# A change to a kernel

A Trainium2 kernel in raw Bass. Each change is traced through the code before it is run; then its result is given, and at the end why.

## The inputs

From the reference program:

~~~python
kernel_name = 'mk_perceiver_d2_seqx_r4_5e82a1'
~~~

The reference program's inputs, by name, type and shape:

~~~text
x: float32 [32, 32, 256]
ctx_1024: float32 [32, 257, 256]
L0_xattn_W: float32 [256, 256]
L0_xattn_b: float32 [256]
L0_attn_w_attn: float32 [256, 768]
L0_attn_b_attn: float32 [768]
L0_attn_w_proj: float32 [256, 256]
L0_attn_b_proj: float32 [256]
L0_ffn_gate_w: float32 [16, 256]
L0_ffn_Wg: float32 [16, 1024, 256]
L0_ffn_Wu: float32 [16, 1024, 256]
L0_ffn_Wd: float32 [16, 256, 1024]
L0_ffn_Sg: float32 [512, 256]
L0_ffn_Su: float32 [512, 256]
L0_ffn_Sd: float32 [256, 512]
L1_xattn_Wq: float32 [256, 512]
L1_xattn_Wk: float32 [256, 512]
L1_xattn_Wv: float32 [256, 512]
L1_xattn_Wo: float32 [512, 256]
L1_xattn_bo: float32 [256]
L1_attn_Wq: float32 [256, 256]
L1_attn_Wk: float32 [256, 256]
L1_attn_Wv: float32 [256, 256]
L1_attn_Wo: float32 [256, 256]
L1_ffn_rW1: float32 [256, 512]
L1_ffn_rb1: float32 [512]
L1_ffn_rW2: float32 [512, 4]
L1_ffn_rb2: float32 [4]
L1_ffn_We1: float32 [4, 256, 1024]
L1_ffn_be1: float32 [4, 1024]
L1_ffn_We2: float32 [4, 1024, 256]
L1_ffn_be2: float32 [4, 256]
~~~

## The kernel

This version passes the check below. Parts that the changes do not touch are left out, as marked.

~~~python
from contextlib import ExitStack
import concourse.bass as bass
import numpy as np
from concourse import mybir
F32 = mybir.dt.float32
F32R = mybir.dt.float32r
U32 = mybir.dt.uint32
ALU = mybir.AluOpType
ACT = mybir.ActivationFunctionType
AX_X = mybir.AxisListType.X
B, L, D = 32, 32, 256
NK = 257
P = 128
T = B * L
G = T // P
BG = P // L
DT = D // P
H, HD = 16, 16
HPT = P // HD
QH = P // L
# ... lines 21 to 23 left out
XH, XD = 8, 64
XI = XH * XD
E1, I1 = 4, 1024
RH = 512
HALF = T // 2
NEG = -1.0e30
EPS = 1e-5
C_ID, C_CAUSAL, C_HEAD, C_BATCH, C_INV, C_COS, C_SIN, C_TRI, C_END = np.cumsum(
    [0, P, L, HPT, BG, L, L, L, E1 * E1]).tolist()
K_B, K_BQ, K_BK, K_RB1, K_BE1, K_END = np.cumsum([0, DT, DT, DT, RH // P, E1 * I1 // P]).tolist()
R_B, R_BV, R_BP, R_BO, R_RB2, R_BE2, R_END = np.cumsum([0, D, D, D, D, E1, E1 * D]).tolist()
def sort_steps(n):
    p = 1
    while p < n:
        k = p
        while k >= 1:
            yield p, k
            k //= 2
        p *= 2
def build(nc, a, out, stop=None):
    with ExitStack() as ctx:
        def sb(name, shape, dt=F32):
            return ctx.enter_context(nc.sbuf_tensor(name, shape, dt))
        def sem(name):
            return ctx.enter_context(nc.semaphore(name))
        bank = [ctx.enter_context(nc.psum_tensor(f"bank{i}", [P, 512], F32)) for i in range(8)]
        x = sb("x", [P, G, D])
        z = sb("z", [P, G, D])
        zT = sb("zT", [P, DT, T])
        const = sb("const", [P, C_END])
        bcol = sb("bcol", [P, K_END])
# ... lines 55 to 63 left out
        small = sb("small", [P, 1024])
# ... lines 65 to 74 left out
        def area(off, *dims):
            return shaped(arena[:, off:off + int(np.prod(dims))], dims)
# ... lines 77 to 86 left out
        ident = const[:, C_ID:C_ID + P]
# ... lines 88 to 96 left out
        def link(eng, ins):
            name, s = ("dve", dve_chain) if eng is nc.vector else ("act", act_chain)
            chain[name] += 1
            ins.then_inc(s, 1)
            eng.wait_ge(s, chain[name])
        def dve_layernorm(k):
# ... lines 103 to 111 left out
            dve.tensor_scalar(veps[:, :], mv[:, :, 1], EPS, None, ALU.add).then_inc(ln_var, 1)
            dve.wait_ge(ln_std, k + 1)
            link(dve, dve.reciprocal(rstd[:, :], std[:, :]))
            for g in range(G):
                dve.tensor_scalar(z[:, g, :], x[:, g, :], mv[:, g, 0:1], rstd[:, g:g + 1],
                                  ALU.subtract, ALU.mult).then_inc(ln_z, 1)
# ... lines 118 to 123 left out
        def act_layernorm(k):
# ... lines 125 to 127 left out
            for j in (0, 2):
                act.wait_ge(ln_turned, 4 * k + j + 1)
                act.activation(zT[:, :, 256 * j:256 * j + 256],
                               bank[j][:, :].rearrange("p (k t) -> p k t", k=DT),
                               ACT.Copy).then_inc(ln_zT_act, 1)
# ... lines 133 to 147 left out
        def staggered(n, *steps):
            for t in range(n + len(steps) - 1):
                for lag, step in reversed(list(enumerate(steps))):
                    if step is not None and 0 <= t - lag < n:
                        step(t - lag)
# ... lines 153 to 159 left out
        keys_loaded = {k: [sem(f"{n}_keys_loaded{s}") for s in range(2)] for k, n in ((0, "a"), (3, "d"))}
        rows_loaded = {k: [sem(f"{n}_rows_loaded{s}") for s in range(2)] for k, n in ((0, "a"), (3, "d"))}
# ... lines 162 to 172 left out
        a_zw, a_zw_out, a_zb, a_zb_out = sem("a_zw"), sem("a_zw_out"), sem("a_zb"), sem("a_zb_out")
        a_s, a_nbias, a_exp, a_edged, a_turn, a_turned = (
            sem("a_s"), sem("a_nbias"), sem("a_exp"), sem("a_edged"), sem("a_turn"), sem("a_turned"))
        a_av, a_norm, a_attturn, a_attturned, a_y, a_x = (
            sem("a_av"), sem("a_norm"), sem("a_attturn"), sem("a_attturned"), sem("a_y"), sem("a_x"))
        def sp_context(sp, k, keys_used, rows_used, per_group):
            for g in range(G):
# ... lines 180 to 182 left out
                sp.dma_start(ringT[s], ctxT_v[g].rearrange("p (k b n) -> p k b n", k=DT, b=BG)).then_inc(keys_loaded[k][s], 16)
                if g >= 2:
                    sp.wait_ge(rows_used, per_group[1] * (g - 1))
                sp.dma_start(ringN[s], ctx_v[g].rearrange("p (b k d) -> p b k d", b=BG, k=2)).then_inc(rows_loaded[k][s], 16)
                if k == 0:
                    dst, src = ringL[s][0:BG, 0:D], last_v[g * BG:g * BG + BG, :]
                else:
                    dst, src = ringL[s][0:1, :].rearrange("o (b d) -> o b d", b=BG), last_v[None, g * BG:g * BG + BG, :]
                sp.dma_start(dst, src).then_inc(rows_loaded[k][s], 16)
        def sp_stage_a(sp):
            sp_context(sp, 0, a_s, a_av, (1, 1))
        def pe_stage_a(pe):
# ... lines 195 to 208 left out
            def scores(g):
                pe.wait_ge(keys_loaded[0][g % 2], 16 * (g // 2 + 1))
                if g >= 2:
                    pe.wait_ge(a_exp, g - 1)
                for b in range(BG):
                    c = g * P + b * L
                    for k in range(DT):
                        i = pe.matmul(bank[g % 2][b * L:b * L + L, 0:NK], zwT[:, k, c:c + L],
                                      ringT[g % 2][:, k, b, :], start=(k == 0), stop=(k == DT - 1))
                i.then_inc(a_s, 1)
            def turn_p(g):
# ... lines 220 to 225 left out
                pe.transpose(bk[0:BG, 2 * P:3 * P], a_edge[g % 2], ident).then_inc(a_turn, 1)
            def values(g):
# ... lines 228 to 231 left out
                o, pT = bank[4 + g % 2], a_pT[g % 2]
# ... lines 233 to 238 left out
            def turn_att(g):
# ... lines 240 to 243 left out
                pe.transpose(bank[6][:, P:2 * P], a_att[g % 2][:, P:2 * P], ident).then_inc(a_attturn, 1)
            def project(g):
# ... lines 246 to 254 left out
        def act_stage_a(act):
            for j in range(4):
                act.wait_ge(a_zw, j + 1)
                m, n = j // 2, j % 2
                act.activation(zwT[:, m, n * 512:n * 512 + 512], bank[4 + j][:, :], ACT.Copy).then_inc(a_zw_out, 1)
            def exps(g):
                act.wait_ge(a_nbias, g + 1)
                if g >= 2:
                    act.wait_ge(a_turn, g - 1)
                act.activation(a_p[g % 2], bank[g % 2][:, 0:NK], ACT.Exp, bias=a_nb[:, g:g + 1],
                               accum_out=a_sum[:, g:g + 1]).then_inc(a_exp, 1)
            def turned_p(g):
# ... lines 267 to 269 left out
                act.activation(a_pT[g % 2][:, 0:2 * P], bank[2 + g % 2][:, 0:2 * P], ACT.Copy)
                act.activation(a_pT[g % 2][0:BG, 2 * P:3 * P], bank[2 + g % 2][0:BG, 2 * P:3 * P],
                               ACT.Copy).then_inc(a_turned, 1)
            def turned_att(g):
# ... lines 274 to 276 left out
                act.activation(a_attT[g % 2], bank[6][:, 0:D], ACT.Copy).then_inc(a_attturned, 1)
            staggered(G, exps, turned_p, None, turned_att)
        def dve_stage_a(dve):
# ... lines 280 to 282 left out
            def maxima(g):
                dve.wait_ge(a_s, g + 1)
                c = slice(g, g + 1)
                link(dve, dve.tensor_reduce(a_max[:, c], bank[g % 2][:, 0:NK], AX_X, ALU.max))
                link(dve, dve.tensor_tensor(a_top[:, c], a_max[:, c], zb[:, c], ALU.add))
                dve.tensor_tensor(a_nb[:, c], zb[:, c], a_top[:, c], ALU.subtract).then_inc(a_nbias, 1)
            def edges(g):
                dve.wait_ge(a_exp, g + 1)
                dve.reciprocal(a_inv[:, g:g + 1], a_sum[:, g:g + 1])
                dve.tensor_scalar(a_edge[g % 2], const[:, C_BATCH:C_BATCH + BG], a_p[g % 2][:, NK - 1:NK], None,
                                  ALU.mult).then_inc(a_edged, 1)
            def normalize(g):
                dve.wait_ge(a_av, g + 1)
                dve.wait_ge(a_edged, g + 1)
                if g >= 2:
                    dve.wait_ge(a_attturn, g - 1)
                dve.tensor_scalar(a_att[g % 2], bank[4 + g % 2][:, 0:D], a_inv[:, g:g + 1], None,
                                  ALU.mult).then_inc(a_norm, 1)
            def residual(g):
                dve.wait_ge(a_y, g + 1)
                dve.scalar_tensor_tensor(out=x[:, g, :], in0=bank[7][:, 0:D], scalar=0.0, in1=x[:, g, :],
                                         op0=ALU.max, op1=ALU.add).then_inc(a_x, 1)
            def maxima_edges(g):
                maxima(g)
# ... lines 307 to 343 stand in the diff
                for kk in range(DT):
                    i = pe.matmul(o, zT[:, kk, g * P:g * P + P], w(2)[:, kk, :], start=(kk == 0),
                                  stop=(kk == DT - 1 and k == 4))
# ... lines 347 to 556 stand in the diff
        def w_e(j):
            return w_even[:, j * DT * D:(j + 1) * DT * D].rearrange("p (k n) -> p k n", k=DT)
        we = [[area(6144 * s, DT, I0), area(6144 * s + 2048, DT, I0), area(6144 * s + 4096, I0 // P, D)]
              for s in range(3)]
        c_gate = w_even[:, 3072:3072 + DT * E0].rearrange("p (k n) -> p k n", k=DT)
        c_sg, c_su = (w_even[:, j * 1024:(j + 1) * 1024].rearrange("p (k n) -> p k n", k=DT) for j in range(2))
        c_sd = w_even[:, 2048:3072].rearrange("p (k n) -> p k n", k=IS // P)
        c_sT = area(18432, IS // P, T)
        c_tmp = [area(22528 + 512 * s, 512) for s in range(2)]
        c_sc = area(23552, T // 2)[0:32 + E0, :]
        c_val = area(24064, C0)[0:32 + E0, :]
# ... lines 568 to 580 left out
        c_m, c_r = small[:, 0:G], small[:, 8:16]
        we_loaded = [sem(f"we_loaded{s}") for s in range(3)]
        z_stored, acc_stored, acc_back = sem("z_stored"), sem("acc_stored"), sem("acc_back")
        c_logit, c_sub, c_exp, c_prob, c_scT, c_sc_out = (
            sem("c_logit"), sem("c_sub"), sem("c_exp"), sem("c_prob"), sem("c_scT"), sem("c_sc_out"))
        c_sgu, c_sgel, c_sh, c_sy, c_sx = sem("c_sgu"), sem("c_sgel"), sem("c_sh"), sem("c_sy"), sem("c_sx")
        c_top, c_topT, c_pick = sem("c_top"), sem("c_topT"), sem("c_pick")
        c_got = [sem(f"c_got{s}") for s in range(E0 // 4)]
        c_xt, c_xt_out, c_gu, c_gel, c_hm = sem("c_xt"), sem("c_xt_out"), sem("c_gu"), sem("c_gel"), sem("c_hm")
        c_ht, c_hT_act, c_hT_dve, c_down, c_eo_out, c_added = (
            sem("c_ht"), sem("c_hT_act"), sem("c_hT_dve"), sem("c_down"), sem("c_eo_out"), sem("c_added"))
        N_TOP = 3 * (C0 // 8) + 2
        def sp_stage_c(sp):
            sp.wait_ge(ln_z, 3 * G)
            sp.dma_start(z_dram.rearrange("(g p) d -> p g d", p=P), z[:, :, :]).then_inc(z_stored, 16)
            for e in range(E0):
# ... lines 597 to 604 left out
                for j, name in enumerate(("we_g", "we_u", "we_d")):
# ... lines 606 to 608 left out
        def pe_stage_c(pe):
# ... lines 610 to 632 left out
            for g in range(G):
                if g == 4:
                    pe.wait_ge(c_top, N_TOP)
                    pe.transpose(bank[4][:, 128:128 + E0], c_val[0:E0, :], ident[0:E0, 0:E0])
                    pe.transpose(bank[4][:, 144:144 + E0], c_idxf[0:E0, :], ident[0:E0, 0:E0]).then_inc(c_topT, 1)
# ... lines 638 to 695 left out
        def act_stage_c(act):
            act.wait_ge(c_sub, 1)
            act.activation(c_p, c_p, ACT.Exp).then_inc(c_exp, 1)
# ... lines 699 to 703 left out
            def x_out(e):
# ... lines 705 to 707 left out
                act.activation(c_xgT[e % 2].rearrange("p k t -> p (k t)"), bank[0][:, 0:D], ACT.Copy).then_inc(c_xt_out, 1)
            x_out(0)
            for e in range(E0):
# ... lines 711 to 718 left out
                act.activation(c_hT[e % 2][:, 0:4, :].rearrange("p m t -> p (m t)"), bank[5][:, :],
                               ACT.Copy).then_inc(c_hT_act, 1)
        def dve_stage_c(dve):
# ... lines 722 to 730 left out
            dve.tensor_tensor(c_p, logits, m_b, ALU.subtract).then_inc(c_sub, 1)
# ... lines 732 to 734 left out
            dve.tensor_tensor(c_p, c_p, r_b, ALU.mult).then_inc(c_prob, 1)
            def shared(c):
                dve.wait_ge(c_sgel, c + 1)
                m, n = c // 2, c % 2
                dve.tensor_tensor(c_sT[:, m, n * 512:n * 512 + 512], bank[2 + c % 2][:, :], c_tmp[c % 2],
                                  ALU.mult).then_inc(c_sh, 1)
# ... lines 741 to 829 left out
        def pe_stage_d(pe):
# ... lines 831 to 840 left out
            for half in range(2):
# ... lines 842 to 853 left out
                def scores(bb):
                    b = b0 + bb
                    s = (b // BG) % 2
                    if b % BG == 0:
                        pe.wait_ge(keys_loaded[3][s], 16 * (b // BG // 2 + 1))
                    for j in range(2):
                        if b >= 1:
                            pe.wait_ge(d_exp, 2 * b - 1 + j)
                        for k in range(DT):
                            i = pe.matmul(bank[j][:, 0:NK], d_qk[:, k, bb, j * P:j * P + P], ringT[s][:, k, b % BG, :],
                                          start=(k == 0), stop=(k == DT - 1))
                        i.then_inc(d_s, 1)
                def turn(bb):
# ... lines 867 to 877 left out
                def values(bb):
# ... lines 879 to 913 left out
        def act_stage_d(act):
# ... lines 915 to 918 left out
            for half in range(2):
# ... lines 920 to 923 left out
                def exps(bb):
                    b = half * (B // 2) + bb
                    for j in range(2):
                        t = 2 * b + j
                        act.wait_ge(d_nbias, t + 1)
                        if b >= 2:
                            act.wait_ge(d_turn, b - 1)
                        act.activation(d_p[b % 2][j], bank[j][:, 0:NK], ACT.Exp, bias=d_nb[:, t:t + 1],
                                       scale=XD ** -0.5, accum_out=d_sum[:, t:t + 1]).then_inc(d_exp, 1)
                def turned(bb):
                    b = half * (B // 2) + bb
                    act.wait_ge(d_turn, b + 1)
                    if b >= 2:
                        act.wait_ge(d_av, b - 1)
                    act.activation(d_pT[b % 2].rearrange("p k r -> p (k r)"), bank[2 + b % 2][:, :], ACT.Copy)
                    act.activation(d_last[b % 2], bank[6][0:1, 0:256], ACT.Copy).then_inc(d_turned, 1)
# ... lines 940 to 943 left out
        def dve_stage_d(dve):
            for half in range(2):
# ... lines 946 to 956 left out
                def normalize(bb):
                    b = half * (B // 2) + bb
                    dve.wait_ge(d_exp, 2 * b + 2)
                    link(dve, dve.reciprocal(d_inv[:, 2 * b:2 * b + 2], d_sum[:, 2 * b:2 * b + 2]))
                    for j in range(2):
                        p = d_p[b % 2][j]
                        dve.tensor_scalar(p, p, d_inv[:, 2 * b + j:2 * b + j + 1], None, ALU.mult).then_inc(d_norm, 1)
# ... lines 964 to 973 left out
                for g in range(4 * half, 4 * half + 4):
                    dve.wait_ge(d_y, g + 1)
                    dve.tensor_tensor(x[:, g, :], bank[g % 2][:, 0:D], x[:, g, :], ALU.add).then_inc(d_x, 1)
# ... lines 977 to 990 left out
        f_loaded = [sem("f_loaded_w1"), sem("f_loaded_w2")]
        f_split = [sem("f_split_w1"), sem("f_split_w2")]
        (f_rhd, f_rh_out, f_logit, f_sub, f_exp, f_cwd, f_h, f_gel, f_y, f_x, f_z_hi, f_z_lo, f_hi, f_lo) = (
            sem("f_" + n) for n in ("rh", "rh_out", "logit", "sub", "exp", "cw", "h", "gel", "y", "x",
# ... lines 995 to 1004 left out
        def pool_stage_f(pool):
            for e in range(E1):
                for j, (raw, (hi, lo)) in enumerate(((f_raw1, f_w1), (f_raw2, f_w2))):
# ... lines 1008 to 1010 left out
                    pool.tensor_copy(hi, raw).then_inc(f_split[j], 1)
                    pool.wait_ge(f_split[j], 2 * e + 1)
                    pool.tensor_tensor(lo, raw, hi.bitcast(F32), ALU.subtract).then_inc(f_split[j], 1)
# ... lines 1014 to 1070 left out
        def act_stage_f(act):
            act.wait_ge(ln_zT_act, 12)
            act.wait_ge(ln_zT_dve, 12)
            for n in range(2):
                act.activation(f_z[0][:, :, n * 512:n * 512 + 512], zT[:, :, n * 512:n * 512 + 512],
                               ACT.Copy).then_inc(f_z_hi, 1)
            for c in range(8):
                m, n = c % 4, c // 4
                act.wait_ge(f_rhd, c + 1)
                act.activation(f_rh[:, m, n * 512:n * 512 + 512], bank[c % 4][:, :], ACT.Gelu,
                               bias=bcol[:, K_RB1 + m:K_RB1 + m + 1]).then_inc(f_rh_out, 1)
            act.wait_ge(f_sub, 1)
            act.activation(f_p, f_p, ACT.Exp).then_inc(f_exp, 1)
            for c in range(8 * NF):
# ... lines 1085 to 1088 left out
                act.activation(f_tmp[c % 2], bank[c % 4][:, :], ACT.Gelu,
                               bias=bcol[:, K_BE1 + e * 8 + m:K_BE1 + e * 8 + m + 1]).then_inc(f_gel, 1)
        def dve_stage_f(dve):
            for n in range(2):
                dve.wait_ge(f_z_hi, n + 1)
                c = slice(n * 512, n * 512 + 512)
                dve.tensor_tensor(f_z[1][:, :, c], zT[:, :, c], f_z[0][:, :, c].bitcast(F32),
                                  ALU.subtract).then_inc(f_z_lo, 1)
# ... lines 1097 to 1100 left out
            dve.tensor_tensor(f_p, lg, m_b, ALU.subtract).then_inc(f_sub, 1)
# ... lines 1102 to 1114 left out
            dve.scalar_tensor_tensor(out=f_cw, in0=f_rank, scalar=2.0, in1=f_p, op0=ALU.is_lt,
                                     op1=ALU.mult).then_inc(f_cwd, 1)
            dve.wait_ge(f_cwd, 1)
            def parts(i):
                for m in range(I1 // P):
# ... lines 1120 to 1123 left out
                    hi, lo = (t[:, m, :] for t in f_hT[i % 2])
                    dve.tensor_copy(hi, f_tmp[c % 2]).then_inc(f_hi, 1)
                    dve.wait_ge(f_hi, c + 1)
                    dve.tensor_tensor(lo, f_tmp[c % 2], hi.bitcast(F32), ALU.subtract).then_inc(f_lo, 1)
            def residual(i):
                e, n = i // 2, i % 2
                for g in range(4):
                    dve.wait_ge(f_y, 4 * i + g + 1)
                    if e:
                        dve.wait_ge(f_x, 4 * (i - 2) + g + 1)
                    xs = x[:, 4 * n + g, :]
                    dve.scalar_tensor_tensor(out=xs, in0=bank[4 + g][:, 0:D], scalar=f_cw[:, 4 * n + g, e:e + 1],
                                             in1=xs, op0=ALU.mult, op1=ALU.add).then_inc(f_x, 1)
            for e in range(E1):
                parts(2 * e)
                parts(2 * e + 1)
                residual(2 * e)
                residual(2 * e + 1)
        block = ctx.enter_context(nc.Block())
        last = 5 if stop is None else stop
        @block.sync
        def _(sp):
            sp.dma_start(x[:, :, :], a["x"].rearrange("(g p) d -> p g d", p=P)).then_inc(loaded_x, 16)
            sp.dma_start(const[:, :], a["const"]).then_inc(loaded_c, 16)
            sp.dma_start(bcol[:, :], a["bcol"]).then_inc(loaded_c, 16)
# ... lines 1149 to 1163 left out
                    stage(sp)
            sp.wait_ge(x_done, last + 1)
            sp.dma_start(out.rearrange("(g p) d -> p g d", p=P), x[:, :, :]).then_inc(stored, 16)
            sp.wait_ge(stored, 16)
        stages = range(last + 1)
        @block.tensor
        def _(pe):
            for k in stages:
                pe_layernorm(k)
                (pe_stage_a, lambda e: pe_self(e, 1, w_b), pe_stage_c, pe_stage_d,
                 lambda e: pe_self(e, 4, w_e), pe_stage_f)[k](pe)
        @block.scalar
# ... lines 1176 to 1190 stand in the diff
        @block.gpsimd
        def _(pool):
            if last >= 1:
                pool_self(pool, 1)
            if last >= 2:
                pool_stage_c(pool)
            if last >= 4:
                pool_self(pool, 4)
            if last >= 5:
                pool_stage_f(pool)
def constants():
# ... lines 1202 to 1204 left out
    c[:, C_CAUSAL:C_CAUSAL + L] = np.where(np.arange(L)[None] <= (p % L)[:, None], 0.0, NEG)
    c[:, C_HEAD:C_HEAD + HPT] = (p // HD)[:, None] == np.arange(HPT)[None]
    c[:, C_BATCH:C_BATCH + BG] = (p // L)[:, None] == np.arange(BG)[None]
    c[:, C_INV:C_INV + L] = (1.0 / np.arange(1, L + 1))[None]
    exponent = np.arange(HD // 2, dtype=np.float32) * np.float32(2.0 / HD)
    inv_freq = np.float32(10000.0) ** (-exponent)
    angles = inv_freq[(p % HD) // 2][:, None] * np.arange(L, dtype=np.float32)[None]
    c[:, C_COS:C_COS + L] = np.cos(angles)
    c[:, C_SIN:C_SIN + L] = np.sin(angles) * np.where(p % 2 == 0, -1.0, 1.0)[:, None]
# ... lines 1214 to 1219 left out
def lay_out(i):
    v = {}
    v["x"] = i["x"].reshape(T, D)
    v["const"] = constants()
    col = lambda w: w.reshape(-1, P).T
    ba = i["L0_attn_b_attn"]
    v["bcol"] = np.concatenate([col(i["L0_xattn_b"]), col(ba[0:D]), col(ba[D:2 * D]), col(i["L1_ffn_rb1"]),
# ... lines 1227 to 1229 left out
    c = i["ctx_1024"].reshape(G, BG, NK, D)
    v["ctxT"] = c.reshape(G, BG, NK, DT, P).transpose(0, 4, 3, 1, 2).reshape(G, P, -1)
    v["ctx"] = c[:, :, 0:2 * P].reshape(G, BG, 2, P, D).transpose(0, 3, 1, 2, 4).reshape(G, P, -1)
    v["ctx_last"] = c[:, :, 2 * P].reshape(B, D)
    w = i["L0_xattn_W"]
    v["w0"] = np.concatenate([tiled(w), tiled(w.T)], 1)
    w = i["L0_attn_w_attn"]
    v["w1"] = np.concatenate([tiled(w[:, 0:D]), tiled(w[:, D:2 * D]), tiled(w[:, 2 * D:]), tiled(i["L0_attn_w_proj"])], 1)
    v["w2"] = np.concatenate([tiled(i["L0_ffn_Sg"].T), tiled(i["L0_ffn_Su"].T), tiled(i["L0_ffn_Sd"].T),
# ... lines 1239 to 1250 left out
def kernel(**inputs):
# ... lines 1252 to 1255 left out
    ins = {k: nc.dram_tensor(f"in_{k}", t.shape, mybir.dt.from_np(t.dtype), kind="ExternalInput").ap()
# ... lines 1257 to 1261 left out
~~~

## The check

Each version is built for the chip and then run in the instruction-level simulator with its race detector on. The run must end, and the outputs must be finite and agree with the reference within bounds. A version can fail by a data race, a semaphore race, a deadlock, NaN or inf, wrong values, a read of memory that it has not written, or a refusal by the build. The simulator fills memory that was never written with NaN and refuses most reads of bytes that still belong to an earlier tile. The race detector takes semaphore waits and drains, with what follows from them, as order. Queue order serves between TensorE's matmuls and transposes, except in the row-tile case below; on another engine it does not order a compute instruction's write after an earlier compute instruction's read, whatever the distance. It also counts as data races, when nothing orders them, two engines on one PSUM bank and 32-partition quadrant, reads included; two matmuls from different row tiles of one tiling mode into one bank and quadrant; and two Pool instructions in which different Q7 cores both read or both write the same 16 partitions, the cores being counted from each operand's start partition. A wait on an engine's compute instruction covers its earlier compute instructions. Most reads of SBUF or PSUM bytes last written under another tensor's name are refused, padding included.

## Change 1, to the kernel above

~~~diff
--- before.py
+++ after.py
@@ -307,37 +307,42 @@
                 edges(g)
             staggered(G, maxima_edges, None, normalize, None, residual)
             dve.wait_ge(a_x, G)
-        Kx = area(0, DT, B, HPT, L)
+        Kx = area(0, 2, DT, B // 2, HPT, L)
         Vx = area(16384, B, NQ, QH, HD)
         S = area(24576, G, H * L)
+        S_rows = S.rearrange("p g (h j) -> p (g h) j", j=L)
         qT = area(28672, DT, T)
         kT = area(30720, DT, T)
         pT = [area(32768 + 512 * s, NQ, P) for s in range(2)]
         vrow = area(33792, G, D)
         yT = area(28672, DT, T)
-        sort_a, sort_b = area(0, G * H * L), area(4096, G * H * L)
-        notfirst = area(8192, G * H * L)
-        sums = area(12288, G * H * L)
-        rot = area(0, DT, T)
-        SELF_SEMS = ("q", "qk_act", "qk_dve", "v", "v_out", "zeroed", "vx", "kx_act", "kx_dve", "roped",
-                     "s", "s_out", "probs", "turn", "turned", "av", "y", "proj", "added", "sorted", "carried")
-        self_sems = {k: {s: sem(f"{n}_{s}") for s in SELF_SEMS} for k, n in ((1, "b"), (4, "e"))}
+        HR = G * H // 2
+        sort_a, sort_b = area(0, HR, L), area(2048, HR, L)
+        notfirst = area(4096, HR, L)
+        sums = area(6144, HR, L)
+        rot = z[:, :, :].rearrange("p g d -> p (g d)")[:, 0:DT * HALF].rearrange("p (k t) -> p k t", k=DT)
+        SELF_SEMS = ("proj", "k_out", "q_out", "v", "v_out", "zeroed", "vx", "kx_act", "kx_dve", "s", "s_out",
+                     "lowered", "probs", "turn", "turned", "av", "y", "out", "added")
+        self_sems = {k: {s: sem(f"{n}_{s}") for s in SELF_SEMS + more}
+                     for k, n, more in ((1, "b", ("sorted", "carried", "flagged")), (4, "e", ("rope", "exp")))}
+        stat = small[:, 0:G * H]
+        stat_b = stat[:, :, None].broadcast_to([P, G * H, L])
+        causal = const[:, None, C_CAUSAL:C_CAUSAL + L].broadcast_to([P, H, L])
+        def halves(t, m, n):
+            return t[:, m, n * HALF:n * HALF + HALF].rearrange("p (b j) -> p b j", j=L)
         def pe_self(pe, k, w):
             q = self_sems[k]
             pe.wait_ge(w_loaded[k], 16)
-            c = 0
-            for n in range(2):
-                for j in range(2):
-                    for m in range(DT):
-                        if c >= 4:
-                            pe.wait_ge(q["qk_act"], c // 4 * 2)
-                            pe.wait_ge(q["qk_dve"], c // 4 * 2)
-                        for kk in range(DT):
-                            i = pe.matmul(bank[c % 4][:, :], w(j)[:, kk, m * P:m * P + P],
-                                          zT[:, kk, n * 512:n * 512 + 512], start=(kk == 0), stop=(kk == DT - 1))
-                        i.then_inc(q["q"], 1)
-                        c += 1
-            for g in range(G):
+            def project_in(n):
+                for c in range(4):
+                    j, m = 1 - c // 2, c % 2
+                    if n:
+                        pe.wait_ge(*((q["k_out"], m + 1) if j else (q["q_out"], m + 1)))
+                    for kk in range(DT):
+                        i = pe.matmul(bank[c][:, :], w(j)[:, kk, m * P:m * P + P],
+                                      zT[:, kk, n * HALF:n * HALF + HALF], start=(kk == 0), stop=(kk == DT - 1))
+                    i.then_inc(q["proj"], 1)
+            def values_in(g):
                 if g >= 4:
                     pe.wait_ge(q["v_out"], g - 3)
                 o = bank[4 + g % 4][:, 0:D]
@@ -347,210 +352,275 @@
                 if k == 1:
                     i = pe.matmul(o, ones[0:1, :], brow[0:1, R_BV:R_BV + D], start=False, stop=True)
                 i.then_inc(q["v"], 1)
-            pe.wait_ge(q["qk_act"], 4)
-            pe.wait_ge(q["qk_dve"], 4)
-            for g in range(G):
+            def scores(g):
                 half = g // 4
-                pe.wait_ge(q["kx_act"], HPT * (half + 1))
-                pe.wait_ge(q["kx_dve"], HPT * (half + 1))
-                if g >= 2:
-                    pe.wait_ge(q["s_out"], g - 1)
+                if g == 0:
+                    pe.wait_ge(q["k_out"], 4)
+                    pe.wait_ge(q["q_out"], 4)
+                if g % 4 == 0:
+                    pe.wait_ge(q["kx_act"], (8, 24)[half] if k == 1 else 8 * (half + 1))
+                    pe.wait_ge(q["kx_dve"], 8 if k == 1 else 8 * (half + 1))
+                    if k == 4:
+                        pe.wait_ge(q["rope"], 8 * (half + 1))
+                if g >= 4:
+                    pe.wait_ge(q["s_out"], g - 3)
                 for b in range(BG):
                     c = g * P + b * L
                     for kk in range(DT):
-                        i = pe.matmul(bank[g % 2][b * L:b * L + L, kk * 256:kk * 256 + 256], qT[:, kk, c:c + L],
-                                      Kx[:, kk, g * BG + b, :, :].rearrange("p h j -> p (h j)"), start=True, stop=True)
+                        i = pe.matmul(bank[g % 4][b * L:b * L + L, kk * 256:kk * 256 + 256], qT[:, kk, c:c + L],
+                                      Kx[:, half, kk, g % 4 * BG + b, :, :].rearrange("p h j -> p (h j)"),
+                                      start=True, stop=True)
                 i.then_inc(q["s"], 1)
-            pe.wait_ge(q["s_out"], G)
             def turn(g):
                 pe.wait_ge(q["probs"], g + 1)
+                if g == 0:
+                    pe.wait_ge(q["v_out"], G)
                 if g >= 2:
                     pe.wait_ge(q["turned"], g - 1)
                 for m in range(NQ):
-                    i = pe.transpose(bank[2 + g % 2][:, m * P:m * P + P], S[:, g, m * P:m * P + P], ident)
+                    i = pe.transpose(bank[4 + g % 2][:, m * P:m * P + P], S[:, g, m * P:m * P + P], ident)
                 i.then_inc(q["turn"], 1)
             def values(g):
                 pe.wait_ge(q["turned"], g + 1)
-                if g == 0:
-                    pe.wait_ge(q["vx"], 1)
-                if g >= 2:
-                    pe.wait_ge(q["y"], g - 1)
+                if g % 4 == 0:
+                    pe.wait_ge(q["vx"], g // 4 + 1)
+                if g >= 1:
+                    pe.wait_ge(q["y"], g)
                 for b in range(BG):
                     for m in range(NQ):
                         r, kk = (m % 2) * 64, m // 2
                         c = kk * P + b * L
-                        i = pe.matmul(bank[4 + g % 2][r:r + 64, c:c + L],
+                        i = pe.matmul(bank[6][r:r + 64, c:c + L],
                                       Vx[:, g * BG + b, m, :, :].rearrange("p h d -> p (h d)"),
                                       pT[g % 2][:, m, b * L:b * L + L], start=True, stop=True)
                 i.then_inc(q["av"], 1)
             def project(g):
                 pe.wait_ge(q["y"], g + 1)
-                if g >= 2:
-                    pe.wait_ge(q["added"], g - 1)
-                o = bank[6 + g % 2][:, 0:D]
+                if k == 1:
+                    if g == 0:
+                        pe.wait_ge(q["s_out"], G)
+                    if g >= 4:
+                        pe.wait_ge(q["added"], g - 3)
+                elif g >= 1:
+                    pe.wait_ge(q["added"], g)
+                o = bank[g % 4 if k == 1 else 7][:, 0:D]
                 for kk in range(DT):
                     i = pe.matmul(o, yT[:, kk, g * P:g * P + P], w(3)[:, kk, :], start=(kk == 0),
                                   stop=(kk == DT - 1 and k == 4))
                 if k == 1:
                     i = pe.matmul(o, ones[0:1, :], brow[0:1, R_BP:R_BP + D], start=False, stop=True)
-                i.then_inc(q["proj"], 1)
-            staggered(G, turn, values, project)
-        def act_self(act, k):
-            q = self_sems[k]
-            for n in range(2):
+                i.then_inc(q["out"], 1)
+            project_in(0)
+            for g in range(G):
+                values_in(g)
+            project_in(1)
+            if k == 1:
+                for g in range(G):
+                    scores(g)
+                staggered(G, turn, values, project)
+            else:
+                staggered(G, scores, None, turn, values, project)
+        def act_spread_keys(act, q, m, n):
+            for h in range(HPT):
+                act.activation(Kx[:, n, m, :, h, :], halves(kT, m, n), ACT.Copy,
+                               scale=const[:, C_HEAD + h:C_HEAD + h + 1]).then_inc(q["kx_act"], 1)
+        def act_turned(act, q, g):
+            act.wait_ge(q["turn"], g + 1)
+            if g >= 2:
+                act.wait_ge(q["av"], g - 1)
+            act.activation(pT[g % 2].rearrange("p m t -> p (m t)"), bank[4 + g % 2][:, :],
+                           ACT.Copy).then_inc(q["turned"], 1)
+        def act_values_out(act, q, g):
+            act.wait_ge(q["av"], g + 1)
+            act.activation(yT[:, :, g * P:g * P + P], bank[6][:, 0:D].rearrange("p (k t) -> p k t", k=DT),
+                           ACT.Copy).then_inc(q["y"], 1)
+        def act_stage_b(act):
+            q = self_sems[1]
+            def keys(n):
                 for m in range(DT):
-                    act.wait_ge(q["q"], 4 * n + 3 + m)
-                    dst = kT[:, m, n * 512:n * 512 + 512]
-                    if k == 1:
-                        i = act.activation(dst, bank[2 + m][:, :], ACT.Identity, bias=bcol[:, K_BK + m:K_BK + m + 1])
-                    else:
-                        i = act.activation(dst, bank[2 + m][:, :], ACT.Copy)
-                    i.then_inc(q["qk_act"], 1)
+                    act.wait_ge(q["proj"], 4 * n + m + 1)
+                    act.activation(kT[:, m, n * HALF:n * HALF + HALF], bank[m][:, :], ACT.Identity,
+                                   bias=bcol[:, K_BK + m:K_BK + m + 1]).then_inc(q["k_out"], 1)
+                act.wait_ge(q["k_out"], 2 * n + 2)
+            keys(0)
+            act_spread_keys(act, q, 0, 0)
+            keys(1)
+            act_spread_keys(act, q, 0, 1)
+            act_spread_keys(act, q, 1, 1)
+            carried = 0
+            def attend(t):
+                if t >= 1:
+                    act_values_out(act, q, t - 1)
+                if t < 4:
+                    act_turned(act, q, t)
+            for half in range(2):
+                src, dst = None, sort_a
+                steps = 0
+                for s, (p_, k_) in enumerate(sort_steps(L)):
+                    if k_ < p_:
+                        act.wait_ge(q["sorted"], 30 * half + 2 * s)
+                        if carried:
+                            act.wait_ge(q["carried"], carried)
+                        c = 2 * p_ // k_
+                        u = [t.rearrange("p r (c i) -> p r c i", i=k_) if c == L // k_ else
+                             t.rearrange("p r (b c i) -> p (r b) c i", c=c, i=k_) for t in (src, dst)]
+                        act.activation(u[1][:, :, 0:c:c - 1, :], u[0][:, :, 0:c:c - 1, :],
+                                       ACT.Copy).then_inc(q["carried"], 1)
+                        carried += 1
+                        if half == 1 and steps <= 4:
+                            attend(steps)
+                        steps += 1
+                    src, dst = dst, (sort_b if dst is sort_a else sort_a)
+                for g in range(4 * half, 4 * half + 4):
+                    act.wait_ge(q["lowered"], g + 1)
+                    act.activation(S[:, g, :], S[:, g, :], ACT.Relu).then_inc(q["probs"], 1)
+            act_turned(act, q, 4)
+            for g in range(4, G):
+                if g + 1 < G:
+                    act_turned(act, q, g + 1)
+                act_values_out(act, q, g)
+        def act_stage_e(act):
+            q = self_sems[4]
+            def keys_queries(n):
+                for c in range(4):
+                    act.wait_ge(q["proj"], 4 * n + c + 1)
+                    dst = (kT, qT)[c // 2]
+                    act.activation(dst[:, c % 2, n * HALF:n * HALF + HALF], bank[c][:, :],
+                                   ACT.Copy).then_inc(q[("k_out", "q_out")[c // 2]], 1)
+            keys_queries(0)
             for g in range(G):
                 act.wait_ge(q["v"], g + 1)
                 act.activation(vrow[:, g, :], bank[4 + g % 4][:, 0:D], ACT.Copy).then_inc(q["v_out"], 1)
-            if k == 1:
-                act.wait_ge(q["qk_act"], 4)
-            else:
-                act.wait_ge(q["roped"], 2)
-            for n in range(2):
-                for h in range(HPT):
-                    act.activation(Kx[:, 0, n * 16:n * 16 + 16, h, :],
-                                   kT[:, 0, n * 512:n * 512 + 512].rearrange("p (b j) -> p b j", j=L),
-                                   ACT.Copy, scale=const[:, C_HEAD + h:C_HEAD + h + 1]).then_inc(q["kx_act"], 1)
-            if k == 1:
-                src, dst, carried = None, sort_a, 0
-                for s, (p_, k_) in enumerate(sort_steps(L)):
-                    if k_ < p_:
-                        act.wait_ge(q["sorted"], 2 * s)
-                        if carried:
-                            act.wait_ge(q["carried"], carried)
-                        c = 2 * p_ // k_
-                        u = [t.rearrange("p (r c i) -> p r c i", c=c, i=k_)[:, :, 0:c:c - 1, :] for t in (src, dst)]
-                        act.activation(u[1], u[0], ACT.Copy).then_inc(q["carried"], 1)
-                        carried += 1
-                    src, dst = dst, (sort_b if dst is sort_a else sort_a)
-                for g in range(G):
-                    act.wait_ge(q["sorted"], 2 * 15 + 1 + g)
-                    act.activation(S[:, g, :], S[:, g, :], ACT.Relu).then_inc(q["probs"], 1)
-            else:
-                for g in range(G):
-                    act.wait_ge(q["sorted"], g + 1)
-                    act.activation(S[:, g, :], S[:, g, :], ACT.Exp, scale=0.25).then_inc(q["carried"], 1)
-            def turned(g):
-                act.wait_ge(q["turn"], g + 1)
-                if g >= 2:
-                    act.wait_ge(q["av"], g - 1)
-                act.activation(pT[g % 2].rearrange("p m t -> p (m t)"), bank[2 + g % 2][:, :],
-                               ACT.Copy).then_inc(q["turned"], 1)
-            staggered(G, turned)
+            act.wait_ge(q["rope"], 4)
+            act_spread_keys(act, q, 0, 0)
+            keys_queries(1)
+            act.wait_ge(q["rope"], 12)
+            act_spread_keys(act, q, 0, 1)
+            def exps(g):
+                act.wait_ge(q["lowered"], g + 1)
+                act.activation(S[:, g, :], S[:, g, :], ACT.Exp, scale=HD ** -0.5).then_inc(q["exp"], 1)
+            staggered(G, exps, None, lambda g: act_turned(act, q, g), lambda g: act_values_out(act, q, g))
         def pool_self(pool, k):
             q = self_sems[k]
             pool.wait_ge(x_done, k)
             pool.memset(arena[:, 16384:24576], 0.0).then_inc(q["zeroed"], 1)
             pool.wait_ge(q["zeroed"], 1)
-            pool.wait_ge(q["v_out"], G)
             vx = Vx.rearrange("p (g b) m h d -> p g b m h d", b=BG)
             vr = vrow.rearrange("p g (m h d) -> p g m h d", m=NQ, h=QH)
-            for b in range(BG):
-                for h in range(QH):
-                    i = pool.tensor_copy(vx[h * L:h * L + L, :, b, :, h, :], vr[b * L:b * L + L, :, :, h, :])
-            i.then_inc(q["vx"], 1)
-        def dve_self(dve, k):
-            q = self_sems[k]
-            for n in range(2):
+            for half in range(2):
+                gs = slice(4 * half, 4 * half + 4)
+                pool.wait_ge(q["v_out"], 4 * half + 4)
+                for b in range(BG):
+                    for h in range(QH):
+                        i = pool.tensor_copy(vx[h * L:h * L + L, gs, b, :, h, :], vr[b * L:b * L + L, gs, :, h, :])
+                i.then_inc(q["vx"], 1)
+            if k == 1:
+                pool.wait_ge(q["s"], 4)
+                pool.wait_ge(q["vx"], 2)
+                pool.memset(notfirst, 1.0).then_inc(q["flagged"], 1)
+                pool.wait_ge(q["flagged"], 1)
+                pool.memset(notfirst[:, :, 0:1], 0.0).then_inc(q["flagged"], 1)
+        def dve_spread_keys(dve, q, m, n):
+            for h in range(HPT):
+                dve.tensor_scalar(Kx[:, n, m, :, h, :], halves(kT, m, n), const[:, C_HEAD + h:C_HEAD + h + 1], None,
+                                  ALU.mult).then_inc(q["kx_dve"], 1)
+        def dve_logits_out(dve, q, g):
+            dve.wait_ge(q["s"], g + 1)
+            dve.tensor_tensor(S[:, g, :].rearrange("p (h j) -> p h j", j=L),
+                              bank[g % 4][:, :].rearrange("p (h j) -> p h j", j=L), causal,
+                              ALU.add).then_inc(q["s_out"], 1)
+        def dve_added(dve, q, g, o):
+            dve.wait_ge(q["out"], g + 1)
+            dve.tensor_tensor(x[:, g, :], o[:, 0:D], x[:, g, :], ALU.add).then_inc(q["added"], 1)
+        def dve_stage_b(dve):
+            q = self_sems[1]
+            def queries(n):
                 for m in range(DT):
-                    dve.wait_ge(q["q"], 4 * n + 1 + m)
-                    dst = qT[:, m, n * 512:n * 512 + 512]
-                    if k == 1:
-                        i = dve.tensor_scalar(dst, bank[m][:, :], bcol[:, K_BQ + m:K_BQ + m + 1], HD ** -0.5,
-                                              ALU.add, ALU.mult)
-                    else:
-                        i = dve.tensor_copy(dst, bank[m][:, :])
-                    i.then_inc(q["qk_dve"], 1)
-            dve.wait_ge(q["qk_act"], 4)
-            if k == 4:
-                dve.wait_ge(q["qk_dve"], 4)
-                swap = [i ^ 1 for i in range(32)]
-                cos, sin = (const[:, None, c:c + L].broadcast_to([P, DT * B, L]) for c in (C_COS, C_SIN))
-                rows = [t.rearrange("p k (b j) -> p (k b) j", j=L) for t in (rot, qT, kT)]
-                for t in (1, 2):
-                    link(dve, dve.stream_shuffle(rot.rearrange("p k t -> p (k t)"),
-                                                 (qT, kT)[t - 1].rearrange("p k t -> p (k t)"), swap))
-                    link(dve, dve.tensor_tensor(rows[0], rows[0], sin, ALU.mult))
-                    link(dve, dve.tensor_tensor(rows[t], rows[t], cos, ALU.mult))
-                    dve.tensor_tensor(rows[t], rows[t], rows[0], ALU.add).then_inc(q["roped"], 1)
-                    dve.wait_ge(q["roped"], t)
-            for n in range(2):
-                for h in range(HPT):
-                    dve.tensor_scalar(Kx[:, 1, n * 16:n * 16 + 16, h, :],
-                                      kT[:, 1, n * 512:n * 512 + 512].rearrange("p (b j) -> p b j", j=L),
-                                      const[:, C_HEAD + h:C_HEAD + h + 1], None, ALU.mult).then_inc(q["kx_dve"], 1)
-            causal = const[:, None, C_CAUSAL:C_CAUSAL + L].broadcast_to([P, H, L])
+                    dve.wait_ge(q["proj"], 4 * n + 3 + m)
+                    dve.tensor_scalar(qT[:, m, n * HALF:n * HALF + HALF], bank[2 + m][:, :],
+                                      bcol[:, K_BQ + m:K_BQ + m + 1], HD ** -0.5, ALU.add,
+                                      ALU.mult).then_inc(q["q_out"], 1)
+            queries(0)
             for g in range(G):
-                dve.wait_ge(q["s"], g + 1)
-                dve.tensor_tensor(S[:, g, :].rearrange("p (h j) -> p h j", j=L),
-                                  bank[g % 2][:, :].rearrange("p (h j) -> p h j", j=L), causal,
-                                  ALU.add).then_inc(q["s_out"], 1)
-            dve.wait_ge(q["s_out"], G)
-            flat = S.rearrange("p g n -> p (g n)")
-            rows = flat.rearrange("p (r j) -> p r j", j=L)
-            stat = small[:, 0:G * H]
-            stat_b = stat[:, :, None].broadcast_to([P, G * H, L])
-            if k == 1:
-                dve.wait_ge(q["s"], G)
-                link(dve, dve.memset(notfirst, 1.0))
-                link(dve, dve.memset(notfirst.rearrange("p (r j) -> p r j", j=L)[:, :, 0:1], 0.0))
-                src, dst = flat, sort_a
-                carried = 0
+                dve.wait_ge(q["v"], g + 1)
+                dve.tensor_copy(vrow[:, g, :], bank[4 + g % 4][:, 0:D]).then_inc(q["v_out"], 1)
+            dve.wait_ge(q["k_out"], 2)
+            dve_spread_keys(dve, q, 1, 0)
+            queries(1)
+            carried = 0
+            for half in range(2):
+                for g in range(4 * half, 4 * half + 4):
+                    dve_logits_out(dve, q, g)
+                dve.wait_ge(q["s_out"], 4 * half + 4)
+                mine = slice(HR * half, HR * half + HR)
+                src, dst = S_rows[:, mine, :], sort_a
                 for s, (p_, k_) in enumerate(sort_steps(L)):
                     if s:
-                        dve.wait_ge(q["sorted"], 2 * s)
-                        dve.wait_ge(q["carried"], carried) if carried else None
-                    if k_ == p_:
-                        u, v = (t.rearrange("p (r c i) -> p r c i", c=2, i=k_) for t in (src, dst))
-                        lo, hi, olo, ohi = u[:, :, 0, :], u[:, :, 1, :], v[:, :, 0, :], v[:, :, 1, :]
-                    else:
-                        u, v = (t.rearrange("p (r n) -> p r n", n=2 * p_)[:, :, k_:2 * p_ - k_]
-                                .rearrange("p r (m c i) -> p r m c i", c=2, i=k_) for t in (src, dst))
-                        lo, hi, olo, ohi = u[:, :, :, 0, :], u[:, :, :, 1, :], v[:, :, :, 0, :], v[:, :, :, 1, :]
+                        dve.wait_ge(q["sorted"], 30 * half + 2 * s)
+                    if carried:
+                        dve.wait_ge(q["carried"], carried)
+                    u, v = (t.rearrange("p r (b n) -> p (r b) n", n=2 * p_) for t in (src, dst))
+                    if k_ < p_:
+                        u, v = (t[:, :, k_:2 * p_ - k_] for t in (u, v))
                         carried += 1
-                    dve.tensor_tensor(olo, lo, hi, ALU.max).then_inc(q["sorted"], 1)
-                    dve.tensor_tensor(ohi, lo, hi, ALU.min).then_inc(q["sorted"], 1)
+                    u, v = (t.rearrange("p r (m c i) -> p r m c i", c=2, i=k_) for t in (u, v))
+                    lo, hi = u[:, :, :, 0, :], u[:, :, :, 1, :]
+                    dve.tensor_tensor(v[:, :, :, 0, :], lo, hi, ALU.max).then_inc(q["sorted"], 1)
+                    dve.tensor_tensor(v[:, :, :, 1, :], lo, hi, ALU.min).then_inc(q["sorted"], 1)
                     src, dst = dst, (sort_b if dst is sort_a else sort_a)
-                dve.wait_ge(q["sorted"], 30)
+                dve.wait_ge(q["sorted"], 30 * half + 30)
                 dve.wait_ge(q["carried"], carried)
-                link(dve, dve.tensor_tensor_scan(sums, notfirst, src, 0.0, ALU.mult, ALU.add))
-                inv = const[:, None, C_INV:C_INV + L].broadcast_to([P, G * H, L])
-                sums_r = sums.rearrange("p (r j) -> p r j", j=L)
-                link(dve, dve.scalar_tensor_tensor(out=sums_r, in0=sums_r, scalar=-1.0, in1=inv,
+                dve.wait_ge(q["flagged"], 2)
+                flat = [t.rearrange("p r j -> p (r j)") for t in (sums, notfirst, src)]
+                link(dve, dve.tensor_tensor_scan(flat[0], flat[1], flat[2], 0.0, ALU.mult, ALU.add))
+                inv = const[:, None, C_INV:C_INV + L].broadcast_to([P, HR, L])
+                link(dve, dve.scalar_tensor_tensor(out=sums, in0=sums, scalar=-1.0, in1=inv,
                                                    op0=ALU.add, op1=ALU.mult))
-                link(dve, dve.tensor_reduce(stat, sums_r, AX_X, ALU.max))
-                for g in range(G):
+                link(dve, dve.tensor_reduce(stat[:, mine], sums, AX_X, ALU.max))
+                for g in range(4 * half, 4 * half + 4):
                     r = slice(g * H, g * H + H)
-                    dve.tensor_tensor(rows[:, r, :], rows[:, r, :], stat_b[:, r, :],
-                                      ALU.subtract).then_inc(q["sorted"], 1)
-            else:
-                for g in range(G):
-                    r = slice(g * H, g * H + H)
-                    link(dve, dve.tensor_reduce(stat[:, r], rows[:, r, :], AX_X, ALU.max))
-                    dve.tensor_tensor(rows[:, r, :], rows[:, r, :], stat_b[:, r, :],
-                                      ALU.subtract).then_inc(q["sorted"], 1)
-                for g in range(G):
-                    r = slice(g * H, g * H + H)
-                    dve.wait_ge(q["carried"], g + 1)
-                    link(dve, dve.tensor_reduce(stat[:, r], rows[:, r, :], AX_X, ALU.add))
-                    link(dve, dve.reciprocal(stat[:, r], stat[:, r]))
-                    dve.tensor_tensor(rows[:, r, :], rows[:, r, :], stat_b[:, r, :],
-                                      ALU.mult).then_inc(q["probs"], 1)
-            def out_T(g):
-                dve.wait_ge(q["av"], g + 1)
-                dve.tensor_copy(yT[:, :, g * P:g * P + P],
-                                bank[4 + g % 2][:, 0:D].rearrange("p (k t) -> p k t", k=DT)).then_inc(q["y"], 1)
-            def residual(g):
-                dve.wait_ge(q["proj"], g + 1)
-                dve.tensor_tensor(x[:, g, :], bank[6 + g % 2][:, 0:D], x[:, g, :], ALU.add).then_inc(q["added"], 1)
-            staggered(G, None, out_T, residual)
+                    dve.tensor_tensor(S_rows[:, r, :], S_rows[:, r, :], stat_b[:, r, :],
+                                      ALU.subtract).then_inc(q["lowered"], 1)
+            for g in range(G):
+                dve_added(dve, q, g, bank[g % 4])
+            dve.wait_ge(q["added"], G)
+        def dve_stage_e(dve):
+            q = self_sems[4]
+            swap = [i ^ 1 for i in range(32)]
+            cos, sin = (const[:, None, c:c + L].broadcast_to([P, B // 2, L]) for c in (C_COS, C_SIN))
+            def rope(t, s, n):
+                done = 8 * n + (0 if t is kT else 4)
+                dve.wait_ge(q[s], 2 * n + 2)
+                c = slice(n * HALF, n * HALF + HALF)
+                for m in range(DT):
+                    i = dve.stream_shuffle(rot[:, m, :], t[:, m, c], swap)
+                link(dve, i)
+                for m in range(DT):
+                    r = rot[:, m, :].rearrange("p (b j) -> p b j", j=L)
+                    dve.tensor_tensor(r, r, sin, ALU.mult)
+                    i = dve.tensor_tensor(halves(t, m, n), halves(t, m, n), cos, ALU.mult)
+                link(dve, i)
+                for m in range(DT):
+                    dve.tensor_tensor(t[:, m, c], t[:, m, c], rot[:, m, :], ALU.add).then_inc(q["rope"], 2)
+                dve.wait_ge(q["rope"], done + 4)
+            for n in range(2):
+                rope(kT, "k_out", n)
+                dve_spread_keys(dve, q, 1, n)
+                rope(qT, "q_out", n)
+            def lower(g):
+                dve_logits_out(dve, q, g)
+                dve.wait_ge(q["s_out"], g + 1)
+                r = slice(g * H, g * H + H)
+                link(dve, dve.tensor_reduce(stat[:, r], S_rows[:, r, :], AX_X, ALU.max))
+                dve.tensor_tensor(S_rows[:, r, :], S_rows[:, r, :], stat_b[:, r, :],
+                                  ALU.subtract).then_inc(q["lowered"], 1)
+            def normalize(g):
+                r = slice(g * H, g * H + H)
+                dve.wait_ge(q["exp"], g + 1)
+                link(dve, dve.tensor_reduce(stat[:, r], S_rows[:, r, :], AX_X, ALU.add))
+                link(dve, dve.reciprocal(stat[:, r], stat[:, r]))
+                dve.tensor_tensor(S_rows[:, r, :], S_rows[:, r, :], stat_b[:, r, :], ALU.mult).then_inc(q["probs"], 1)
+            staggered(G, lower, normalize, None, None, lambda g: dve_added(dve, q, g, bank[7]))
             dve.wait_ge(q["added"], G)
         def w_b(j):
             return w_odd[:, j * DT * D:(j + 1) * DT * D].rearrange("p (k n) -> p k n", k=DT)
@@ -1176,15 +1246,13 @@
         def _(act):
             for k in stages:
                 act_layernorm(k)
-                (act_stage_a, lambda e: act_self(e, 1), act_stage_c, act_stage_d,
-                 lambda e: act_self(e, 4), act_stage_f)[k](act)
+                (act_stage_a, act_stage_b, act_stage_c, act_stage_d, act_stage_e, act_stage_f)[k](act)
         @block.vector
         def _(dve):
             dve.memset(ones[:, :], 1.0)
             for k in stages:
                 dve_layernorm(k)
-                (dve_stage_a, lambda e: dve_self(e, 1), dve_stage_c, dve_stage_d,
-                 lambda e: dve_self(e, 4), dve_stage_f)[k](dve)
+                (dve_stage_a, dve_stage_b, dve_stage_c, dve_stage_d, dve_stage_e, dve_stage_f)[k](dve)
                 if k == 5:
                     dve.wait_ge(f_x, 4 * NF)
                 dve_end_stage(dve)
~~~

### Trace

1. Hunks in order.
 - Layout: `Kx` becomes `area(0, 2, DT, B // 2, HPT, L)`. `sort_a`, `sort_b`, `notfirst` and `sums` shrink to 64 rows each at 0, 2048, 4096 and 6144. `rot` moves into `z`. The semaphore names change.
 - PE: `project_in`, `values_in`, `scores` on banks 0-3, `turn` on 4-5, `values` on 6, `project` on g%4 or 7.
 - ACT: `act_stage_b` and `act_stage_e`, now with `yT` evacuation.
 - Pool: Vx is built in halves, and Pool writes `notfirst`.
 - DVE: `dve_stage_b` sorts in two halves; `dve_stage_e` applies rope by halves.
 - Dispatch: the per-engine tuples name the new functions.

2. Space and names. `Kx` is 2·2·16·8·32 = 16384 elements, as before. Half 0 is 0..8191 and half 1 is 8192..16383. The four sort areas end at 8192, all inside half 0. They are all arena views, so names agree. Semaphores go from 42 to 22+21 = 43, one more. `rot` takes 1024 of the 2048 columns of `z`, and `stream_shuffle` writes them before any read.

3. Input projections. c=0,1 give keys into banks 0,1 and c=2,3 give queries into banks 2,3. Stage b ACT waits `4*n + m + 1` for `bank[m]`; DVE waits `4*n + 3 + m` for `bank[2 + m]`: values 1,2,3,4, then 5..8. For n=1 PE waits `k_out` or `q_out` at m+1 before reusing each bank. Each semaphore has one incrementing engine per stage; `v_out` is DVE in b and ACT in e, on separate semaphores. `values_in(4)` waits `v_out` 1 for bank 4. These counts agree.

4. Can scores read keys too early in b? The ACT order is spread (0,0) = 8, (0,1) = 16, (1,1) = 24; PE waits `(8, 24)[half]`. DVE supplies (m=1, n=0), count 8. `act_spread_keys` follows `k_out` 2n+2, and DVE waits `k_out` 2. PE indexes `Kx[:, half, kk, g % 4 * BG + b]`, matching the writers' `Kx[:, n, m, :, h, :]`. Closed.

5. Can the first sort overwrite keys still being read? DVE's `dve_logits_out(3)` waits `s` 4, and PE program order up to that matmul finishes every half-0 read. Pool also waits `s` 4 before `notfirst`. Scores 4..7 read 8192 and up, so they overlap nothing. ACT carries start only after `sorted`, which follows those DVE waits.

6. Sort by hand. Step 0 goes S→sort_a, step 1 sort_a→sort_b, step 2 (p=2, k=1) sort_b→sort_a. ACT's own flip gives the same buffers at s=2, and it waits `sorted` 4. Ends 0 and 3 are copied by `0:c:c-1` with c=4; DVE merges columns 1..2. Step 14 ends in sort_a. Half 1 starts after `sorted` 30, `carried` 10 and the linked scan, so rewriting sort_a is ordered. ACT in half 1 waits 30+2s, starting at 34. For p=16, DVE's b=1 and ACT's unmerged form both describe 64 rows of 32. The operands keep a partition and three free dimensions.

7. `notfirst` and Pool. The Vx copies each span 32 partitions, while the memset spans 128, so different cores may write partitions 32-47. `pool.wait_ge(q["vx"], 2)` orders the memset after them, and `flagged` 1 orders the second memset. The Trainium skill's GPSIMD page says consecutive Pool instructions are no barrier, and these waits answer that. DVE waits `flagged` 2 before the scan. Vx half copies follow `zeroed` 1 and `v_out` 4 or 8; PE waits `vx` 1 or 2.

8. Does ACT's interleaving deadlock in b? `attend(0)` waits `turn` 1, which needs `probs` 1 from half 0: already issued. PE order per trip is project, values, turn. attend(1) waits `av` 1, available after `turned` 1, then `turn` 2. attend(4) waits `av` 4; PE issues `values(3)` before `turn(4)`, the first that needs half-1 probs. `project(0..3)` wait only `y` and `s_out` 8, which DVE raises before its second sort. `project(4)` waits `added` 1, from DVE's tail, which needs only `out` 1. The ACT tail `turned(5)` needs `turn` 6, after `values(4)` with `turned` 5 and `y` 4. It drains.

9. PSUM sharing in b. `turn(0)` waits `v_out` 8 before bank 4. `values(g)` waits `y` g before rewriting bank 6. Projects begin after `s_out` 8 and reuse a bank at `added` g-3. Each of these separates a pair of engines on a bank. The PSUM page counts reads against reads as collisions too; no two readers share a bank unordered here.

10. `yT` over `qT`. Both are `area(28672, DT, T)`. In e, `values(0)` issues before `scores(3)`, so can ACT's `yT` write hit live queries? Group g occupies the same columns in both, and `scores(g)` precedes `values(g)` on PE. ACT waits `av` g+1, so only dead columns are overwritten. In b all scores come first.

11. Rope. The shuffles write `rot`, a link follows, then the in-place sin and cos products, another link, then the adds, each incrementing by 2. The totals are 4 (k0), 8 (q0), 12 (k1), 16 (q1). ACT waits 4 and 12; PE waits 8 and 16. The next shuffle follows `done + 4`, so `rot` reuse is ordered. PE's LN transposes of `z` precede `proj`, which precedes `k_out`. The Trainium skill's overview says compute semaphores count by 1; whether a step of 2 is refused is not printed, and the arithmetic itself is unambiguous.

12. Stage e progress. At t=4 PE needs `y` 1, `turned` 2, `probs` 3 and `s_out` 1, all from trip 3 or earlier on ACT and DVE. DVE's `added(0)` needs `out` 1, from PE's t=4, and `project(1)` needs `added` 1 at t=5. `normalize(g)` needs `exp` g+1, issued after `lower(g)`. `stat` rewrites follow `exp`, hence `lowered`. Bank 7 is free after `v_out` 8. No cycle.

13. Unseen lines might still wait on old names such as `proj`; they are left out and carry no verdict.

14. Nothing printed fails. The riskiest new access is the half-0 sort and `notfirst` overwriting `Kx` while PE runs scores 4..7, closed by the `s` 4 waits and the half-major `Kx`. The forecast is a pass, with the increment of 2 and the unseen semaphore users as the remaining doubt.

Verdict before the run: it passes the check (chance of passing: 83 in 100).

### Result

The version passed the check.

## Why change 1 passed

A near version failed with a data race:

~~~text
RaceCondition: Serialization hazard (Pool instruction with Q7 core 0 writing SBUF partitions 32-47 then Pool instruction with Q7 core 2 writing SBUF partitions 32-47): the earlier instruction is Pool instruction #35 and engine Pool is only synchronized with Pool instructions through #5 when the current instruction issues; two Q7 cores both reading, or both writing, the same 16 SBUF partitions at the same time can corrupt data and hang the Pool engine (seen on trn2 hardware). Make the Pool engine wait for the earlier instruction's completion before it issues the current one.
Earlier instruction:
[cut]
~~~

From that version to this one:

~~~diff
--- before.py
+++ after.py
@@ -517,4 +517,5 @@
             if k == 1:
                 pool.wait_ge(q["s"], 4)
+                pool.wait_ge(q["vx"], 2)
                 pool.memset(notfirst, 1.0).then_inc(q["flagged"], 1)
                 pool.wait_ge(q["flagged"], 1)
~~~

The place most likely to break is Pool's `pool.memset(notfirst, 1.0)`, which follows the `Vx` copies on the same queue. `notfirst` and `Vx` share no bytes, so byte dependencies do not matter here.

The deciding rule comes from the check's text and the message. Two Pool instructions must not let different Q7 cores write the same 16 partitions while unordered, with cores counted from each operand's start partition. A copy into `vx[h * L:h * L + L, ...]` with h = 1 starts at partition 32, so core 0 writes 32-47. The memset starts at 0, so core 2 writes 32-47. The GPSIMD page adds that consecutive Pool instructions are no barrier between cores.

`pool.wait_ge(q["s"], 4)` cannot order them, because `scores` does not wait on `vx`. `pool.wait_ge(q["vx"], 2)` does: the last copy of each half raises `vx`, and a wait on an engine's compute instruction covers its earlier compute instructions.

The near version lacks only that line. Its message names core 0, then core 2, writing 32-47. The tensors are cut off, but of the writes in `pool_self` only a `Vx` copy with h = 1 starts at partition 32, and the added line stands directly before this memset, so these two are the pair.

Before the change, `pool_self` had no Pool memset after its copies: DVE wrote `notfirst`.

The trace in hindsight. Step 7 decided it: it named partitions 32-47, the copies against the full-width memset, and `pool.wait_ge(q["vx"], 2)`. The list in step 9 leaves out the `k_out` 4 and `q_out` 4 waits that free banks 0-3 before `scores(0)`. Recounts agree: 42 to 43 semaphores, 64 rows per half, ten carries, a first half-1 ACT wait of 34, and rope totals 4, 8, 12, 16.

Step 14 ranked the sort over `Kx` as the riskiest access, while the near version broke at the place step 7 had already closed. Step 11 left open the increment of 2, and step 13 left open unseen users of old semaphore names; the pass settles both for the build and simulator. Step 11's order of the `z` transposes rests partly on left-out layer-norm lines. A chip run is not run.

To carry over. When a change adds a Pool instruction with a different start partition after other Pool work, map each operand's Q7 cores from its start and look for a completion wait between them, even where the bytes are disjoint. A wait on another engine helps only if that engine had waited for the earlier Pool work, directly or through a chain of waits on other engines.
